# A change to a kernel

A Trainium2 kernel in raw Bass. Each change is traced through the code before it is run; then its result is given, and at the end why.

## The inputs

From the reference program:

~~~python
kernel_name = 'mk_cond_resid_d2_seqx_r8_9a8d7d'
~~~

The reference program's inputs, by name, type and shape:

~~~text
x: float32 [128, 32, 256]
itok_Bx257_0_4111: int32 [128, 257]
itok_B_37_3939: int32 [128]
itok_B_0_7: int32 [128]
fside_8xS_0: float32 [8, 32]
L0_cond_Wq: float32 [256, 256]
L0_cond_Wk: float32 [128, 256]
L0_cond_Wv: float32 [128, 256]
L0_cond_Wo: float32 [256, 256]
L0_cond_q_norm_scale: float32 [32]
L0_cond_k_norm_scale: float32 [32]
L0_cond_k_blocks: float32 [4112, 4, 16, 32]
L0_cond_v_blocks: float32 [4112, 4, 16, 32]
L1_cond_weights: float32 [8, 32, 32]
~~~

## The kernel

This version passes the check below. Parts that the changes do not touch are left out, as marked.

~~~python
from contextlib import ExitStack
import concourse.bass as bass
from concourse import mybir
ALU = mybir.AluOpType
ACT = mybir.ActivationFunctionType
AX = mybir.AxisListType.X
F32 = mybir.dt.float32
BF16 = mybir.dt.bfloat16
I32 = mybir.dt.int32
I16 = mybir.dt.int16
P = 128
B, T, D = 128, 32, 256
G, M, HD = 4, 2, 32
HALF = HD // 2
GH = G * HD
BLOCK = 16
NBLK = 257
CBLK = 16 * NBLK
WINDOW = 128
TILES = B * T // P
SEEN_AT = 7
K_SCATTERS, Q_SCATTERS = 14, 5
BT = P // T
ROW = 2 * GH
PAIR = 2
NR = 80
WIN = PAIR * NR
NSUB = 8
NW = 3
JW = WINDOW // BLOCK + 3
RB = BLOCK // PAIR
RING = 8
LAG = 1
GT = 4
NGRP = TILES // GT
SCALE = float(D) ** -0.5
EPS = 1e-6
BIG = 2.0 ** 100
MISS = 131072.0
MAGIC = 12582912.0
INV2PI = 0.15915494309189535
TWO_PI = (6.28125, 0.00193500518798828125, 3.019915981956753e-07)
HALF_PI = 1.5707963267948966
PI_IN = 3.1415925
CONST_COLS = [("iota", NBLK), ("upos", WIN), ("inv", HALF), ("jwin", JW), ("tcol", 1), ("batch", 1), ("oprow", RB), ("eps", 1),
              ("ident", P), ("dmask", T), ("blk1", P), ("bdm", BT), ("earlier", 5 * P)]
CO = {}
NCONST = 0
# ... lines 49 to 51 left out
def attention_kernel(nc, xT, x, table, p0, p0T, subj, wkvT, wqT, woT, qs, ks, cache, wsub, consts, sel4, out):
    blk_dram = nc.dram_tensor("block_scratch", [B, JW], F32, kind="Internal").ap()
    ws_dram = nc.dram_tensor("subject_scratch", [B, HD * (HD + 1)], F32, kind="Internal").ap()
    merged = nc.dram_tensor("merged_blocks", [B * NW * BLOCK, ROW], F32, kind="Internal").ap()
    mask_dram = nc.dram_tensor("mask_scratch", [TILES, T, BT, WIN], BF16, kind="Internal").ap()
    with ExitStack() as ctx:
        def sb(name, shape, dt=F32):
            return ctx.enter_context(nc.sbuf_tensor(name, shape, dt))
        def sem(name):
            return ctx.enter_context(nc.semaphore(name))
        bank = [ctx.enter_context(nc.psum_tensor(f"bank{i}", [P, 512], F32)) for i in range(8)]
# ... lines 63 to 95 left out
        gidx = sb("gidx", [NR, 2, B], I32)
        gcur = [sb(f"gcur{i}", [NR, 2, BT], I32) for i in range(2)]
# ... lines 98 to 115 left out
        mask = [sb(f"mask{i}", [P, BT, WIN], BF16) for i in range(2)]
# ... lines 117 to 132 left out
        kT, sm, pr = ([tflat[:, (2 * a + i) * 2 * WIN:(2 * a + i + 1) * 2 * WIN].rearrange("p (m w) -> p m w", m=2)
                       for i in range(2)] for a in range(3))
        nmax = [sb(f"nmax{i}", [P, M]) for i in range(2)]
        pT = [sb(f"pT{i}", [P, PAIR, M, P]) for i in range(2)]
        rsum = [sb(f"rsum{i}", [P, BT * M]) for i in range(2)]
# ... lines 138 to 145 left out
        def c(name):
            return cst[:, CO[name][0]:CO[name][1]]
# ... lines 148 to 161 left out
        mask_in = [sem(f"mask_in{i}") for i in range(2)]
# ... lines 163 to 199 left out
        win_in = [sem(f"win_in{i}") for i in range(RING)]
        gcur_done = sem("gcur_done")
        pool_passed = sem("pool_passed")
        dve_passed = sem("dve_passed")
        kt_ps = sem("kt_ps")
        kt_done = sem("kt_done")
        s_done = sem("s_done")
        sm_done = sem("sm_done")
        exp_done = sem("exp_done")
        pt_ps = sem("pt_ps")
        pt_done = sem("pt_done")
        pv_done = sem("pv_done")
        rinv_done = sem("rinv_done")
# ... lines 213 to 226 left out
        proj_bank = [(bank[a], bank[a + 1]) for a in (0, 2, 6)]
        def alone(eng, sem_):
            eng.sem_inc(sem_, 1)
        def sizes(cnt):
            heads = G if cnt < NGRP else 2 * G
            return cnt % 2, "k" if cnt < NGRP else "q", heads, GT * heads * HD, cnt % NGRP
        def rope_a(eng, cnt):
            k, w, heads, n, grp = sizes(cnt)
            eng.wait_ge(nrm_done, cnt + 1)
            if cnt >= 2:
                eng.wait_ge(rope_done, cnt - 1)
            a = nrm[:, k, 0:n].rearrange("p (t h d) -> p t h d", t=GT, h=heads)
            cc = ccss[w][0][:, grp * GT:(grp + 1) * GT, :].rearrange("p t (o d) -> p t o d", o=1)\
                .broadcast_to([P, GT, heads, HD])
            eng.tensor_tensor(ra[:, k, 0:n].rearrange("p (t h d) -> p t h d", t=GT, h=heads), a, cc, ALU.mult)\
                .then_inc(ra_done, 1)
        def runs(emit):
            def driver(eng):
                emit(0, True, False)
                with eng.Fori(1, B // 8 - 1) as it:
                    emit(it, False, False)
                emit(B // 8 - 1, False, True)
            return driver
        @block.sync
        def _(sp):
            sp.dma_start(tab_i[:, :], table).then_inc(idx_in, 16)
            sp.dma_start(p0_i[:, 0:1], p0.rearrange("(b o) -> b o", o=1)).then_inc(idx_in, 16)
            sp.dma_start(subj_i[:, :], subj.rearrange("(b o) -> b o", o=1)).then_inc(subj_in, 16)
            sp.dma_start(cst[:, :], consts).then_inc(cst_in, 16)
            def load_xt(grp):
                sp.dma_start(qT[:, grp * GT:(grp + 1) * GT, :, :], xT[:, grp * GT:(grp + 1) * GT, :, :]).then_inc(xt_in[grp], 16)
            load_xt(0)
            load_xt(1)
            sp.wait_ge(blk_rdy, 1)
            sp.dma_start(blk_dram, blkw[:, :]).then_inc(blk_stored, 16)
            sp.wait_ge(blk_stored, 16)
            sp.dma_start(wrow[:, :, :].rearrange("p b j -> p (b j)"),
                         blk_dram.rearrange("b j -> (b j)").partition_broadcast(P)).then_inc(wrow_in, 16)
            for grp in range(2, 6):
                load_xt(grp)
            sp.wait_ge(ws_got, 16)
            sp.dma_start(ws_dram, wall).then_inc(ws_stored, 16)
            sp.wait_ge(ws_stored, 16)
            for q in range(BT):
                sp.dma_start(wsg[q * HD:(q + 1) * HD, :, :],
                             ws_dram.rearrange("(i q) (c e) -> q c i e", q=BT, c=HD)[q]).then_inc(ws_in, 16)
            sp.wait_ge(blk_out[0], 16)
            for grp in range(6, NGRP):
                load_xt(grp)
            sp.wait_ge(mask_out, 16 * BT)
            def load_mask(tile, k):
                for g in range(G):
                    sp.dma_start(mask[k][g * T:(g + 1) * T, :, :].rearrange("t q w -> t (q w)"),
                                 mask_dram[bass.ds(tile, 1), :, :, :].rearrange("i t q w -> (i t) (q w)"))\
                        .then_inc(mask_in[k], 16)
            def load_x(tile, k):
                sp.dma_start(xin[k][:, :], x[bass.ts(tile, P), :]).then_inc(x_in[k], 16)
            def step(it, first, last_):
                for k in range(2):
                    tile = it * 2 + k
                    if not last_:
                        sp.wait_ge(sm_done, tile * 4 + 4)
                        load_mask(tile + 2, k)
                        sp.wait_ge(x1_done, tile + 1)
                        load_x(tile + 2, k)
                    sp.wait_ge(ob_done, tile + 1)
                    sp.dma_start(out[bass.ts(tile, P), :], ob[k][:, :]).then_inc(o_out[k], 16)
            for k in range(2):
                load_mask(k, k)
                load_x(k, k)
            runs(step)(sp)
            for k in range(2):
                sp.wait_ge(o_out[k], 16 * (TILES // 2))
        @block.gpsimd
        def _(pool):
            pool.wait_ge(subj_in, 16)
            pool.indirect_dma_start(wall, None, wsub, bass.IndirectOffsetOnAxis(ap=subj_i[:, :], axis=0),
                                    bounds_check=NSUB - 1, oob_is_err=False).then_inc(ws_got, 16)
            for i in range(2):
                pool.memset(qbd[i][:, :, :, :], 0.0).then_inc(zeroed, 1)
# ... lines 307 to 309 left out
            def fetch_blocks(i, w):
                pool.indirect_dma_start(blk_st[i], None, cache.rearrange("(r a) c -> r (a c)", a=BLOCK),
                                        bass.IndirectOffsetOnAxis(ap=blk_i[:, w:w + 1], axis=0),
                                        bounds_check=CBLK - 1, oob_is_err=False).then_inc(blk_in[i], 16)
            def store_blocks(i, w):
                pool.wait_ge(blk_in[i], 16)
                pool.dma_start(merged.rearrange("(b w o) c -> b w (o c)", w=NW, o=BLOCK)[:, w, :], blk_st[i])\
                    .then_inc(blk_out[w], 16)
# ... lines 318 to 322 left out
            def tables(w, sc_):
                cc, ss = ccss[w]
                lo_b, hi_b = (sc_[:, h * HALF:(h + 1) * HALF].rearrange("p (o d) -> p o d", o=1)
                              .broadcast_to([P, TILES, HALF]) for h in range(2))
                pool.tensor_tensor(cc[:, :, 0:HALF], cs[:, :, :], lo_b, ALU.mult)
                pool.tensor_tensor(cc[:, :, HALF:HD], cs[:, :, :], hi_b, ALU.mult)
                pool.tensor_tensor(ss[:, :, 0:HALF], minus_sn[:, :, :], hi_b, ALU.mult)
                pool.tensor_tensor(ss[:, :, HALF:HD], sn[:, :, :], lo_b, ALU.mult).then_inc(rope_rdy, 1)
# ... lines 331 to 336 left out
            def scatter(i):
                if i % GT == 0:
                    pool.wait_ge(rope_done, i // GT + 1)
                    pool.wait_ge(vcopy, 2 * (i // GT) + 2)
                pool.indirect_dma_start(merged, bass.IndirectOffsetOnAxis(ap=sidx[:, i:i + 1], axis=0), kvn[:, i, :], None,
                                        bounds_check=B * NW * BLOCK - 1, oob_is_err=False).then_inc(scat, 16)
            for w in range(NW):
                pool.wait_ge(blk_out[w], 16)
# ... lines 345 to 353 left out
            def gather_old(index, k):
                pool.indirect_dma_start(kv[k][0:NR, :, :, :].rearrange("p a b c -> p (a b c)"), None,
                                        cache.rearrange("(r a) c -> r (a c)", a=PAIR),
                                        bass.IndirectOffsetOnAxis(ap=index, axis=0),
                                        bounds_check=CBLK * RB - 1, oob_is_err=False).then_inc(old_in[k], 16)
            def gather_new(index, k):
                pool.indirect_dma_start(kv[k][0:NR, :, :, :].rearrange("p a b c -> p (a b c)"), None,
                                        merged.rearrange("(r a) c -> r (a c)", a=PAIR),
                                        bass.IndirectOffsetOnAxis(ap=index, axis=0),
                                        bounds_check=B * NW * RB - 1, oob_is_err=False).then_inc(win_in[k], 16)
            pool.wait_ge(gidx_rdy, 1)
            pool.wait_ge(zeroed, 8)
# ... lines 366 to 368 left out
            for n in range(RING - LAG):
                pool.wait_ge(old_in[n], 16)
                gather_new(gidx[:, 1, n:n + 1], n)
                if n + 4 < RING:
                    gather_old(gidx[:, 0, n + 4:n + 5], n + 4)
            def step(it, first, last_):
                for k in range(2):
                    tile = it * 2 + k
                    if not last_:
                        pool.wait_ge(gcur_done, tile + 1)
                    for j in range(4):
                        if not last_:
                            pool.wait_ge(pv_done, tile * 4 + (j + 1))
                            alone(pool, pool_passed)
                            gather_old(gcur[k][:, 0, j:j + 1], 4 * k + j)
                        if last_ and (k == 1 or j >= LAG):
                            continue
                        kn, jn = (k, j - LAG) if j >= LAG else (1 - k, j + 4 - LAG)
                        pool.wait_ge(old_in[4 * kn + jn], 16 * (it + (1 if kn > k else 2)))
                        alone(pool, pool_passed)
                        gather_new(gidx[:, 1, 4 + jn:5 + jn] if first and kn > k else gcur[kn][:, 1, jn:jn + 1], 4 * kn + jn)
            runs(step)(pool)
        @block.scalar
        def _(act):
            act.dma_start(small_i[:, 0, :], p0T).then_inc(small_in, 16)
            act.dma_start(sel4_sb[:, :], sel4).then_inc(small_in, 16)
            act.dma_start(wkv[:, :, :], wkvT.rearrange("(c p) n -> p c n", p=P)).then_inc(w_in, 16)
            act.dma_start(wq[:, :, :], wqT.rearrange("(c p) n -> p c n", p=P)).then_inc(w_in, 16)
            act.dma_start(wo[:, :, :], woT.rearrange("(m p) n -> p m n", p=P)).then_inc(w_in, 16)
            act.dma_start(qs_sb[:, :], qs.partition_broadcast(P)).then_inc(w_in, 16)
            act.dma_start(ks_sb[:, :], ks.partition_broadcast(P)).then_inc(w_in, 16)
            u2 = c("upos").rearrange("p (e n) -> p e n", e=PAIR)
            NLOW = WINDOW // PAIR
            def masks(tiles):
                for i in tiles:
                    nc.scalar.activation(mrow[:, i, :, 0:NLOW], u2[:, :, 0:NLOW], ACT.Relu, bias=lo[:, i:i + 1], scale=-BIG)
                    nc.scalar.activation(mrow[:, i, :, NLOW:NR], u2[:, :, NLOW:NR], ACT.Relu, bias=hi[:, i:i + 1], scale=BIG)\
                        .then_inc(mrow_rdy, 1)
            def store_masks():
                act.wait_ge(mrow_rdy, TILES)
                for q in range(BT):
                    act.dma_start(mask_dram[:, :, q, :].rearrange("i t w -> t i w"),
                                  mrow[q * T:(q + 1) * T, :, :, :].rearrange("p i e n -> p i (e n)")).then_inc(mask_out, 16)
            act.wait_ge(cst_in, 16)
            act.wait_ge(bounds_rdy, 1)
            masks(range(0, 8))
            act.wait_ge(ang_rdy, 1)
            nc.scalar.activation(sn[:, :, :], red[:, :, :], ACT.Sin).then_inc(sin_done, 1)
            act.wait_ge(ang_rdy, 2)
            nc.scalar.activation(cs[:, :, :], kk[:, :, :], ACT.Sin).then_inc(sin_done, 1)
            nc.scalar.activation(minus_sn[:, :, :], red[:, :, :], ACT.Sin, scale=-1.0).then_inc(sin_done, 1)
            def root(grp_cnt, k, n):
                act.wait_ge(ss_done, grp_cnt + 1)
                nc.scalar.activation(rms[:, k, 0:n], ssum[:, k, 0:n], ACT.Sqrt, bias=c("eps"), scale=1.0 / HD)\
                    .then_inc(rms_done, 1)
            def squares(cnt):
                k = cnt % 2
                for h in range(2):
                    act.wait_ge(proj_done, cnt * 2 + (h + 1))
                    if h == 0 and cnt >= 2:
                        act.wait_ge(ss_done, cnt - 1)
                    ps = proj_bank[cnt % 3][h]
                    src = ps[:, :].rearrange("p (t n) -> p t n", t=2)
                    if cnt == SEEN_AT // GT and h == 0:
                        act.wait_ge(found_ps, 1)
                    if cnt < NGRP:
                        nc.scalar.activation(sq[:, k, h * 2 * GH:(h + 1) * 2 * GH].rearrange("p (t n) -> p t n", t=2),
                                             src[:, :, 0:GH], ACT.Square).then_inc(sq_done, 1)
                        nc.scalar.activation(kvn[:, slice(cnt * GT + 2 * h, cnt * GT + 2 * h + 2), GH:ROW], src[:, :, GH:2 * GH], ACT.Copy)\
                            .then_inc(vcopy, 1)
                    else:
                        nc.scalar.activation(sq[:, k, h * 4 * GH:(h + 1) * 4 * GH], ps[:, :], ACT.Square)\
                            .then_inc(sq_done, 1)
            def evac(grp):
                for h in range(2):
                    act.wait_ge(qt_ps, 2 * grp + h + 1)
                    nc.scalar.activation(qT[:, slice(grp * GT + 2 * h, grp * GT + 2 * h + 2), :, :].rearrange("p t m q -> p (t m q)"),
                                         bank[4 + h][:, :], ACT.Copy).then_inc(qt_done, 1)
            def clear_kv(i):
                act.wait_ge(blk_out[1], 16)
                act.wait_ge(blk_out[2], 16)
                zero = c("iota")[64:P, 0:1].broadcast_to([P - 64, RING // 4 * PAIR * ROW])
                nc.scalar.activation(kv_all[64:P, i * RING // 4:(i + 1) * RING // 4, :, :, :].rearrange("p r a b c -> p (r a b c)"),
                                     zero, ACT.Copy).then_inc(zeroed, 1)
            squares(0)
            squares(1)
            masks(range(8, 14))
            for cnt in range(2 * NGRP):
                if cnt >= 2:
                    squares(cnt)
                if cnt < 6:
                    masks(range(14 + 3 * cnt, 17 + 3 * cnt))
                elif cnt == 6:
                    store_masks()
                if 8 <= cnt < 12:
                    clear_kv(cnt - 8)
                root(cnt, cnt % 2, GT * G if cnt < NGRP else GT * 2 * G)
                if cnt >= NGRP + 3:
                    evac(cnt - NGRP - 3)
            for grp in range(NGRP - 3, NGRP):
                evac(grp)
            def kt_evac(m, k):
                act.wait_ge(kt_ps, m + 1)
                nc.scalar.activation(kT[k][:, :, :].rearrange("p b (e n) -> p (b e) n", e=PAIR),
                                     bank[4][:, :].rearrange("p (b n) -> p b n", b=4)[:, :, 0:NR],
                                     ACT.Copy).then_inc(kt_done, 1)
            def make_qbd(tile, k, g):
                nc.scalar.activation(qbd[k][g * HD:(g + 1) * HD, :, :, g * T:(g + 1) * T],
                                     qT[g * HD:(g + 1) * HD, bass.ds(tile, 1), :, :].rearrange(
                                         "p o m (q t) -> p (o q) m t", q=BT), ACT.Copy, scale=-1.0).then_inc(qbd_done, 1)
            act.wait_ge(zeroed, 8)
            act.wait_ge(qt_done, NB1)
            for g in range(G):
                make_qbd(0, 0, g)
            kt_evac(0, 0)
            def step(it, first, last_):
                for j in range(8):
                    n = it * 8 + j
                    b2 = j % 2
                    act.wait_ge(sm_done, n + 1)
                    if not (first and j < 2):
                        act.wait_ge(pt_ps, n - 1)
                    if j % 4 == 0 and not first:
                        act.wait_ge(rinv_done, it * 2 + (j // 4 - 1))
                    for m in range(M):
                        col = (j % 4) * M + m
                        ins = nc.scalar.activation(pr[b2][:, m, :], sm[b2][:, m, :], ACT.Exp,
                                                   bias=nmax[b2][:, m:m + 1], scale=-1.0,
                                                   accum_out=rsum[j // 4][:, col:col + 1])
                    ins.then_inc(exp_done, 1)
                    if j % 2 == 0 and not (last_ and j == 6):
                        if not (first and j == 0):
                            act.wait_ge(s_done, n)
                        kt_evac(it * 4 + (j // 2 + 1), (j // 2 + 1) % 2)
                    if not (last_ and j >= 4):
                        if j % 4 == 0 and not (first and j == 0):
                            act.wait_ge(s_done, n)
                        for g in ((0,), (1, 2), (3,), ())[j % 4]:
                            make_qbd(it * 2 + (j // 4 + 1), (j // 4 + 1) % 2, g)
            runs(step)(act)
        @block.vector
        def _(dve):
            n_chain = [0]
            def link(ins):
                n_chain[0] += 1
                ins.then_inc(chain, 1)
                dve.wait_ge(chain, n_chain[0])
            V = nc.vector
            dve.wait_ge(small_in, 32)
            link(V.tensor_scalar(small_i[:, 1, :], small_i[:, 0, :], 1, None, ALU.bitwise_and))
            V.tensor_copy(small[:, :, :], small_i[:, :, :]).then_inc(small_rdy, 1)
            dve.wait_ge(idx_in, 32)
            V.tensor_copy(tab[:, :], tab_i[:, :])
            V.tensor_scalar(p0_i[:, 1:2], p0_i[:, 0:1], 4, None, ALU.arith_shift_right)
            link(V.tensor_scalar(p0_i[:, 2:3], p0_i[:, 0:1], BLOCK - 1, None, ALU.bitwise_and))
            V.tensor_copy(pra[:, 0:1], p0_i[:, 2:3])
            V.tensor_copy(pra[:, 1:2], p0_i[:, 1:2])
            link(V.tensor_scalar(p0_i[:, 0:1], p0_i[:, 2:3], 1, None, ALU.add))
            link(V.tensor_scalar(p0_i[:, 0:1], p0_i[:, 0:1], 1, None, ALU.arith_shift_right))
            V.tensor_copy(pra[:, 2:3], p0_i[:, 0:1])
            dve.wait_ge(cst_in, 16)
            link(V.tensor_scalar(slot[:, :], c("jwin"), pra[:, 1:2], 0.0, ALU.add, ALU.max))
            link(V.tensor_scalar(slot[:, :], slot[:, :], float(NBLK - 1), None, ALU.min))
            for j in range(JW):
                link(V.scalar_tensor_tensor(junk[:, :], c("iota"), slot[:, j:j + 1], tab[:, :], ALU.is_equal, ALU.mult,
                                            accum_out=blkw[:, j:j + 1]))
            V.tensor_copy(blk_i[:, :], blkw[:, JW - NW:JW]).then_inc(blk_rdy, 1)
            dve.wait_ge(small_ps, 1)
            ps = bank[4]
            V.tensor_scalar(pos[:, :], ps[:, 0:TILES], c("tcol"), None, ALU.add)
            link(V.tensor_scalar(par[:, :], ps[:, TILES:2 * TILES], 1.0, None, ALU.mult))
            link(V.scalar_tensor_tensor(nlo[:, :], ps[:, 0:TILES], -128.0, par[:, :], ALU.add, ALU.add))
            V.tensor_scalar(nlo2[:, :], par[:, :], c("tcol"), -1.0, ALU.subtract, ALU.add)
            link(V.tensor_scalar(hi[:, :], par[:, :], -1.0, c("tcol"), ALU.mult, ALU.add))
            V.tensor_scalar(hi[:, :], hi[:, :], 128.0, -BIG, ALU.add, ALU.mult)
            link(V.tensor_tensor(nlo[:, :], nlo[:, :], nlo2[:, :], ALU.min))
            link(V.tensor_scalar(lo[:, :], nlo[:, :], -BIG, None, ALU.mult))
            dve.sem_inc(bounds_rdy, 1)
# ... lines 547 to 549 left out
            def reduced(dest, shift):
                link(V.tensor_scalar(kk[:, :, :], ang[:, :, :], INV2PI, shift / (2 * 3.141592653589793), ALU.mult, ALU.add))
                link(V.tensor_scalar(kk[:, :, :], kk[:, :, :], MAGIC, None, ALU.add))
                link(V.tensor_scalar(kk[:, :, :], kk[:, :, :], MAGIC, None, ALU.subtract))
                link(V.scalar_tensor_tensor(dest[:, :, :], kk[:, :, :], -TWO_PI[0], ang[:, :, :], ALU.mult, ALU.add))
                link(V.scalar_tensor_tensor(dest[:, :, :], kk[:, :, :], -TWO_PI[1], dest[:, :, :], ALU.mult, ALU.add))
                link(V.scalar_tensor_tensor(dest[:, :, :], kk[:, :, :], -TWO_PI[2], dest[:, :, :], ALU.mult, ALU.add))
# ... lines 557 to 560 left out
            link(V.tensor_scalar(cs[:, :, :], cs[:, :, :], HALF_PI, PI_IN, ALU.add, ALU.min))
            V.tensor_scalar(kk[:, :, :], cs[:, :, :], -PI_IN, None, ALU.max).then_inc(ang_rdy, 1)
            dve.wait_ge(w_in, 80)
            for sc_ in (qs_sb, ks_sb):
# ... lines 565 to 626 left out
            def sums(cnt):
                k, _, heads, n, grp = sizes(cnt)
                dve.wait_ge(sq_done, 2 * cnt + 2)
                V.tensor_reduce(ssum[:, k, 0:GT * heads], sq[:, k, 0:n].rearrange("p (a d) -> p a d", d=HD), AX, ALU.add)\
                    .then_inc(ss_done, 1)
            def invert(cnt):
                k, _, heads, _, _ = sizes(cnt)
                dve.wait_ge(rms_done, cnt + 1)
                V.reciprocal(rin[:, k, 0:GT * heads], rms[:, k, 0:GT * heads]).then_inc(rin_done, 1)
            def norm(cnt):
                k, _, heads, n, grp = sizes(cnt)
                dve.wait_ge(rin_done, cnt + 1)
                for h in range(2):
                    src = proj_bank[cnt % 3][h][:, :].rearrange("p (t a d) -> p t a d", t=2, d=HD)[:, :, 0:heads, :]
                    rv = rin[:, k, h * 2 * heads:(h + 1) * 2 * heads].rearrange("p (t a o) -> p t a o", t=2, o=1)\
                        .broadcast_to([P, 2, heads, HD])
                    ins = V.tensor_tensor(nrm[:, k, h * n // 2:(h + 1) * n // 2].rearrange("p (t a d) -> p t a d", t=2, d=HD),
                                          src, rv, ALU.mult)
                ins.then_inc(nrm_done, 1)
            def rope_b(cnt):
                k, w, heads, n, grp = sizes(cnt)
                if grp == 0:
                    dve.wait_ge(rope_rdy, 1 + cnt // NGRP)
                dve.wait_ge(nrm_done, cnt + 1)
                v4 = nrm[:, k, 0:n].rearrange("p (t a d) -> p t a d", t=GT, d=HD)
                o4 = rb[:, k, 0:n].rearrange("p (t a d) -> p t a d", t=GT, d=HD)
                ss = ccss[w][1][:, grp * GT:(grp + 1) * GT, :].rearrange("p t (o d) -> p t o d", o=1)
                for h in range(2):
                    ins = V.tensor_tensor(o4[:, :, :, h * HALF:(h + 1) * HALF], v4[:, :, :, (1 - h) * HALF:(2 - h) * HALF],
                                          ss[:, :, :, h * HALF:(h + 1) * HALF].broadcast_to([P, GT, heads, HALF]), ALU.mult)
                ins.then_inc(rb_done, 1)
            def roped(cnt):
                k, _, heads, n, grp = sizes(cnt)
                dve.wait_ge(rb_done, cnt + 1)
                dve.wait_ge(ra_done, cnt + 1)
                if cnt < NGRP:
                    dest = kvn[:, grp * GT:(grp + 1) * GT, 0:GH]
                else:
                    if grp >= 2:
                        dve.wait_ge(qt_ps, 2 * grp - 2)
                    dest = qr[:, k, :, :, :].rearrange("p t m q -> p t (m q)")
                V.tensor_tensor(dest, ra[:, k, 0:n].rearrange("p (t n) -> p t n", t=GT),
                                rb[:, k, 0:n].rearrange("p (t n) -> p t n", t=GT), ALU.add).then_inc(rope_done, 1)
            dve.wait_ge(blk_out[0], 16)
            sums(0)
            for cnt in range(2 * NGRP):
# ... lines 673 to 683 left out
                if cnt == 0:
                    dve.wait_ge(dst_ps, 1)
                    V.tensor_copy(sidx[:, :], bank[5][:, 128:128 + TILES]).then_inc(sidx_rdy, 1)
                elif cnt == 4:
                    gather_rows()
                elif cnt == 8:
                    dve.wait_ge(rows_ps, 1)
                    V.tensor_copy(gidx[:, :, :].rearrange("p s b -> p (s b)"), bank[4][0:NR, 0:2 * B]).then_inc(gidx_rdy, 1)
            roped(2 * NGRP - 1)
            def pt_evac(n, k, free):
                dve.wait_ge(pt_ps, n + 1)
                if free is not None:
                    dve.wait_ge(pv_done, free)
                V.tensor_copy(pT[k][0:NR, :, :, :].rearrange("p e m q -> p (e m q)"), bank[2 + k][0:NR, :])\
                    .then_inc(pt_done, 1)
            def diag(tile, k):
                dve.wait_ge(exp_done, tile * 4 + 4)
                V.reciprocal(rinv[:, :], rsum[k][:, :]).then_inc(rinv_done, 1)
                dve.wait_ge(rinv_done, tile + 1)
                V.tensor_tensor(rdiag[:, :, :], c("dmask").rearrange("p (o t) -> p o t", o=1).broadcast_to([P, BT * M, T]),
                                rinv[:, :].rearrange("p (n o) -> p n o", o=1).broadcast_to([P, BT * M, T]), ALU.mult)\
                    .then_inc(rdiag_done, 1)
            def rbc_copy(tile):
                dve.wait_ge(pv_done, tile * 4 + 4)
                dve.wait_ge(r_done, tile + 1)
                V.tensor_copy(rbc[:, :, :].rearrange("p a t -> p (a t)"), bank[5][:, 256:512]).then_inc(rbc_done, 1)
            def normed(tile, k, wait_wo):
                rbc_copy(tile)
                dve.wait_ge(rbc_done, tile + 1)
                if wait_wo:
                    dve.wait_ge(wo_done, tile)
                V.tensor_tensor(oT[:, :, :, :].rearrange("p m b t -> p b m t"),
                                bank[5][:, 0:256].rearrange("p (b m t) -> p b m t", b=BT, m=M),
                                rbc[:, :, :].rearrange("p (b m) t -> p b m t", b=BT), ALU.mult).then_inc(on_done, 1)
            def residual(tile, k, it2):
                dve.wait_ge(wo_done, tile + 1)
                dve.wait_ge(x_in[k], it2)
                V.tensor_tensor(x1[k][:, :], bank[6][:, 0:D], xin[k][:, :], ALU.add).then_inc(x1_done, 1)
            def result(tile, k, stored):
                dve.wait_ge(l1_done, tile + 1)
                if stored is not None:
                    dve.wait_ge(o_out[k], stored)
                V.scalar_tensor_tensor(ob[k][:, :], bank[7][:, 0:D], wsg[:, bass.ds(tile, 1), HD:HD + 1].rearrange("p o d -> p (o d)"),
                                       x1[k][:, :], ALU.add, ALU.add).then_inc(ob_done, 1)
            def step(it, first, last_):
                for j in range(8):
                    n = it * 8 + j
                    b2 = j % 2
                    if j % 4 == 0:
                        dve.wait_ge(mask_in[j // 4], it * 64 + 64)
                    dve.wait_ge(s_done, n + 1)
                    if not (first and j < 2):
                        dve.wait_ge(exp_done, n - 1)
                    alone(dve, dve_passed)
                    for m in range(M):
                        ins = V.tensor_tensor_reduce(out=sm[b2][:, m, :], in0=bank[b2][:, m * WIN:(m + 1) * WIN],
                                                     in1=mask[j // 4][:, j % 4, :],
                                                     scale=SCALE, scalar=3.0e38, op0=ALU.add, op1=ALU.min,
                                                     accum_out=nmax[b2][:, m:m + 1])
                    ins.then_inc(sm_done, 1)
                    if j % 4 == 1 and not last_:
                        for q in range(BT):
                            dve.wait_ge(win_in[j - 1 + q], 16 * (it + 1))
                        alone(dve, dve_passed)
                        V.tensor_copy(gcur[j // 4][:, :, :], gidx[:, :, bass.ds(it * 8 + (4 * (j // 4) + RING), 4)])\
                            .then_inc(gcur_done, 1)
                    tl = it * 2 + (j // 4 - 1)
                    tk = (j // 4 + 1) % 2
                    tail = not (first and j < 4)
                    if j % 4 == 0 and tail:
                        diag(tl, tk)
                        make_wbd(tl, tk, not (isinstance(it, int) and tl <= 1))
                    if not (first and j == 0):
                        pt_evac(n - 1, (j - 1) % 2, None if first and j <= 2 else n - 2)
                    if not tail or j % 4 == 0:
                        continue
                    if j % 4 == 1:
                        normed(tl, tk, not (first and j < 8 and j // 4 == 1))
                    elif j % 4 == 2:
                        residual(tl, tk, 16 * (it + 1) if j > 4 else 16 * it)
                    else:
                        result(tl, tk, None if first else (16 * it if j > 4 else 16 * (it - 1)) if not isinstance(it, int)
                               else max(0, 16 * it if j > 4 else 16 * (it - 1)) or None)
            def make_wbd(tile, k, used):
                if used:
                    dve.wait_ge(l1_done, tile - 1)
                w = wsg[:, bass.ds(tile, 1), 0:HD].broadcast_to([P, BT, HD])
                m = c("bdm").rearrange("p (q o) -> p q o", o=1).broadcast_to([P, BT, HD])
                V.tensor_tensor(wbd[k][:, :, :], w, m, ALU.mult).then_inc(wbd_done, 1)
            dve.wait_ge(zeroed, 8)
            dve.wait_ge(ws_in, 16 * BT)
            step(0, True, False)
            step(1, False, False)
            with dve.Fori(2, B // 8 - 1) as it:
                step(it, False, False)
            step(B // 8 - 1, False, True)
            tl = TILES - 1
            diag(tl, 1)
            pt_evac(B - 1, 1, B - 2)
            make_wbd(tl, 1, True)
            normed(tl, 1, True)
            residual(tl, 1, 16 * (TILES // 2))
            result(tl, 1, 16 * (TILES // 2 - 1))
        @block.tensor
        def _(pe):
            mm = nc.tensor.matmul
            pe.wait_ge(small_rdy, 1)
            mm(bank[4][:, 0:2 * TILES], sel4_sb[:, :], small[:, :, :].rearrange("q a i -> q (a i)"),
               start=True, stop=True).then_inc(small_ps, 1)
            pe.wait_ge(w_in, 80)
            def project(cnt):
                w = wkv if cnt < NGRP else wq
                pe.wait_ge(xt_in[cnt % NGRP], 16)
                if cnt >= 3:
                    pe.wait_ge(nrm_done, cnt - 2)
                    pe.wait_ge(vcopy, 2 * min(cnt - 2, NGRP))
                    pe.wait_ge(sq_done, 2 * (cnt - 2))
                for h in range(2):
                    for t2 in range(2):
                        for c_ in range(2):
                            ins = mm(proj_bank[cnt % 3][h][:, t2 * 2 * GH:(t2 + 1) * 2 * GH],
                                     qT[:, cnt % NGRP * GT + 2 * h + t2, c_, :], w[:, c_, :],
                                     start=(c_ == 0), stop=(c_ == 1))
                    ins.then_inc(proj_done, 1)
            def q_transposes(grp, k):
                pe.wait_ge(rope_done, NGRP + grp + 1)
                for h in range(2):
                    if grp >= 1:
                        pe.wait_ge(qt_done, 2 * grp - 1 + h)
                    for t2 in range(2):
                        for m in range(M):
                            ins = nc.tensor.transpose(bank[4 + h][:, (t2 * M + m) * P:(t2 * M + m + 1) * P],
                                                      qr[:, k, 2 * h + t2, m, :], ident)
                    ins.then_inc(qt_ps, 1)
# ... lines 818 to 820 left out
            for w in range(NW):
                for w2 in range(NW):
                    ins = mm(bank[5][:, w * (BLOCK + 1):(w + 1) * (BLOCK + 1)], same[:, w2, w, :], cover[:, w2, :],
                             start=(w2 == 0), stop=(w2 == NW - 1))
            ins.then_inc(lost_ps, 1)
            pe.wait_ge(names_rdy, 1)
            pe.wait_ge(seen_rdy, 1)
            for j in range(JW):
                for w2 in range(NW):
                    ins = mm(bank[4][:, 128 + 3 * j:131 + 3 * j], seen[:, w2, j, :], names[:, w2, :],
                             start=(w2 == 0), stop=(w2 == NW - 1))
            ins.then_inc(found_ps, 1)
# ... lines 833 to 846 left out
            for grp in range(NGRP - 3, NGRP):
                q_transposes(grp, grp % 2)
            def keys_t(slots, landed, free):
                if free is not None:
                    pe.wait_ge(kt_done, free)
                for i, s in enumerate(slots):
                    pe.wait_ge(win_in[s], landed)
                    for e in range(PAIR):
                        ins = nc.tensor.transpose(bank[4][:, (i * PAIR + e) * P:(i * PAIR + e + 1) * P],
                                                  kv[s][:, e, 0, :], ident)
                ins.then_inc(kt_ps, 1)
            def scores(j, n, pair, tile, free):
                pe.wait_ge(kt_done, pair + 1)
                pe.wait_ge(qbd_done, tile * G + G)
                if free is not None:
                    pe.wait_ge(sm_done, free)
                for m in range(M):
                    ins = mm(bank[j % 2][:, m * WIN:(m + 1) * WIN], qbd[(j // 4) % 2][:, j % 4, m, :],
                             kT[(j // 2) % 2][:, j % 2, :], start=True, stop=True)
                ins.then_inc(s_done, 1)
            def pv(n, j, free):
                k = j % 2
                pe.wait_ge(pt_done, n)
                if free is not None:
                    pe.wait_ge(on_done, free)
                for e in range(PAIR):
                    for g in range(G):
                        ins = mm(bank[5][g * HD:(g + 1) * HD, (j % 4) * 64:(j % 4) * 64 + 64],
                                 kv[j][:, e, 1, g * HD:(g + 1) * HD], pT[k][:, e, :, g * T:(g + 1) * T],
                                 start=(e == 0), stop=(e == PAIR - 1))
                ins.then_inc(pv_done, 1)
            def recips(tile, free):
                pe.wait_ge(rdiag_done, tile + 1)
                if free:
                    pe.wait_ge(on_done, tile)
                mm(bank[5][:, 256:512], c("blk1"), rdiag[:, :, :].rearrange("p a t -> p (a t)"),
                   start=True, stop=True).then_inc(r_done, 1)
            def out_proj(tile, free):
                pe.wait_ge(on_done, tile + 1)
                if free:
                    pe.wait_ge(x1_done, tile)
                for m in range(M):
                    ins = mm(bank[6][:, 0:D], oT[:, m, :, :].rearrange("p b t -> p (b t)"), wo[:, m, :],
                             start=(m == 0), stop=(m == M - 1))
                ins.then_inc(wo_done, 1)
            def subject(tile, k, free):
                pe.wait_ge(x1_done, tile + 1)
                pe.wait_ge(wbd_done, tile + 1)
                if free:
                    pe.wait_ge(ob_done, tile)
                mm(bank[7][:, 0:D], wbd[k][:, :, :].rearrange("p a b -> p (a b)"), x1[k][:, :],
                   start=True, stop=True).then_inc(l1_done, 1)
            pe.wait_ge(qt_done, NB1)
            pe.wait_ge(zeroed, 8)
            keys_t((0, 1), 16, None)
            scores(0, 0, 0, 0, None)
            def step(it, first, last_):
                for j in range(8):
                    n = it * 8 + j
                    tl = it * 2 + (j // 4 - 1)
                    tk = (j // 4 + 1) % 2
                    tail = not (first and j < 4)
                    if j % 4 != 1 and not (first and j == 0):
                        pv(n, (j - 1) % 8, None)
                    if not (last_ and j == 7):
                        scores((j + 1) % 8, n + 1, it * 4 + (j + 1) // 2, it * 2 + (j + 1) // 4, None if first and j < 1 else n)
                    pe.wait_ge(exp_done, n + 1)
                    if not (first and j < 2):
                        pe.wait_ge(pt_done, n - 1)
                    for e in range(PAIR):
                        for m in range(M):
                            ins = nc.tensor.transpose(bank[2 + j % 2][0:NR, (e * M + m) * P:(e * M + m + 1) * P],
                                                      pr[j % 2][:, m, e * NR:(e + 1) * NR], ident)
                    ins.then_inc(pt_ps, 1)
                    if j % 2 == 0 and not (last_ and j == 6):
                        keys_t(((j + 2) % 8, (j + 3) % 8), 16 * (it + 1) if j < 6 else 16 * (it + 2), it * 4 + (j // 2 + 1))
                    if tail and j % 4 == 0:
                        recips(tl, not (first and j == 4))
                    if j % 4 == 1:
                        pv(n, (j - 1) % 8, tl + 1 if tail else None)
                    if tail and j % 4 == 1:
                        out_proj(tl, not (first and j == 5))
                    if tail and j % 4 == 2:
                        subject(tl, tk, not (first and j == 6))
            runs(step)(pe)
            tl = TILES - 1
            recips(tl, True)
            pv(B, 7, None)
            out_proj(tl, True)
            subject(tl, 1, True)
def host_constants():
    import numpy as np
    v = {}
    p = np.arange(P)
    v["iota"] = np.tile(np.arange(NBLK), (P, 1))
    v["upos"] = np.tile((np.arange(PAIR)[:, None] + PAIR * np.arange(NR)[None, :]).ravel(), (P, 1))
    freq = np.float32(1) / np.power(np.float32(10000), np.arange(HALF, dtype=np.float32) / np.float32(HALF))
    v["inv"] = np.tile(freq, (P, 1))
    v["jwin"] = np.tile(np.arange(JW) - WINDOW // BLOCK, (P, 1))
    v["tcol"] = (p % T)[:, None]
    v["batch"] = p[:, None]
    v["oprow"] = np.tile(np.arange(RB), (P, 1))
    v["eps"] = np.full((P, 1), EPS)
    v["ident"] = np.eye(P)
    v["dmask"] = (p % T)[:, None] == np.arange(T)[None, :]
    v["blk1"] = (p // T)[:, None] == (p // HD)[None, :]
    v["bdm"] = (p // T)[:, None] == np.arange(BT)[None, :]
    v["earlier"] = np.concatenate([p[None, :] <= p[:, None]] * 2 + [p[None, :] < p[:, None]] * 3, axis=1)
    consts = np.concatenate([np.asarray(v[n], np.float32) for n, _ in CONST_COLS], axis=1)
    sel4 = (np.arange(BT)[:, None] == (p // T)[None, :]).astype(np.float32)
    return np.ascontiguousarray(consts), sel4
def kernel(x, itok_Bx257_0_4111, itok_B_37_3939, itok_B_0_7, fside_8xS_0, L0_cond_Wq, L0_cond_Wk, L0_cond_Wv,
# ... lines 959 to 973 left out
    ins = {
        "xT": xf.reshape(TILES, P, 2, P).transpose(3, 0, 2, 1), "x": xf, "table": a(itok_Bx257_0_4111), "p0": a(itok_B_37_3939),
        "p0T": a(itok_B_37_3939).reshape(TILES, BT).T, "subj": a(itok_B_0_7),
        "wkvT": wkv, "wqT": wq, "woT": wo, "qs": a(L0_cond_q_norm_scale), "ks": a(L0_cond_k_norm_scale),
        "cache": cache, "wsub": wsub, "consts": consts, "sel4": sel4,
    }
    nc = bacc.Bacc("TRN2", target_bir_lowering=False, num_devices=1)
    arrays, args = {}, []
    for name, v in ins.items():
        v = np.ascontiguousarray(v)
        arrays[f"in_{name}"] = v
        args.append(nc.dram_tensor(f"in_{name}", v.shape, mybir.dt.from_np(v.dtype), kind="ExternalInput").ap())
    out = nc.dram_tensor("out", (B * T, D), F32, kind="ExternalOutput").ap()
# ... lines 987 to 990 left out
~~~

## The check

Each version is built for the chip and then run in the instruction-level simulator with its race detector on. The run must end, and the outputs must be finite and agree with the reference within bounds. A version can fail by a data race, a semaphore race, a deadlock, NaN or inf, wrong values, a read of memory that it has not written, or a refusal by the build. The simulator fills memory that was never written with NaN and refuses most reads of bytes that still belong to an earlier tile.

## Change 1, to the kernel above

~~~diff
--- before.py
+++ after.py
@@ -478,33 +478,38 @@
                                          "p o m (q t) -> p (o q) m t", q=BT), ACT.Copy, scale=-1.0).then_inc(qbd_done, 1)
             act.wait_ge(zeroed, 8)
             act.wait_ge(qt_done, NB1)
+            def exps(n, j, waits):
+                act.wait_ge(sm_done, n + 1)
+                if waits:
+                    act.wait_ge(pt_ps, n - 1)
+                for m in range(M):
+                    col = (j % 4) * M + m
+                    ins = nc.scalar.activation(pr[j % 2][:, m, :], sm[j % 2][:, m, :], ACT.Exp,
+                                               bias=nmax[j % 2][:, m:m + 1], scale=-1.0,
+                                               accum_out=rsum[j // 4][:, col:col + 1])
+                ins.then_inc(exp_done, 1)
             for g in range(G):
                 make_qbd(0, 0, g)
+            for g in range(2):
+                make_qbd(1, 1, g)
             kt_evac(0, 0)
+            exps(0, 0, False)
             def step(it, first, last_):
                 for j in range(8):
                     n = it * 8 + j
-                    b2 = j % 2
-                    act.wait_ge(sm_done, n + 1)
-                    if not (first and j < 2):
-                        act.wait_ge(pt_ps, n - 1)
-                    if j % 4 == 0 and not first:
-                        act.wait_ge(rinv_done, it * 2 + (j // 4 - 1))
-                    for m in range(M):
-                        col = (j % 4) * M + m
-                        ins = nc.scalar.activation(pr[b2][:, m, :], sm[b2][:, m, :], ACT.Exp,
-                                                   bias=nmax[b2][:, m:m + 1], scale=-1.0,
-                                                   accum_out=rsum[j // 4][:, col:col + 1])
-                    ins.then_inc(exp_done, 1)
                     if j % 2 == 0 and not (last_ and j == 6):
                         if not (first and j == 0):
                             act.wait_ge(s_done, n)
                         kt_evac(it * 4 + (j // 2 + 1), (j // 2 + 1) % 2)
-                    if not (last_ and j >= 4):
-                        if j % 4 == 0 and not (first and j == 0):
-                            act.wait_ge(s_done, n)
-                        for g in ((0,), (1, 2), (3,), ())[j % 4]:
-                            make_qbd(it * 2 + (j // 4 + 1), (j // 4 + 1) % 2, g)
+                    if not (last_ and j == 7):
+                        if j % 4 == 3 and not (first and j == 3):
+                            act.wait_ge(rinv_done, it * 2 + (j // 4))
+                        exps(n + 1, (j + 1) % 8, not (first and j == 0))
+                    ahead = j // 4 + (2 if j % 4 >= 2 else 1)
+                    if not (last_ and ahead >= 2):
+                        if j % 4 == 2:
+                            act.wait_ge(s_done, n + 2)
+                        make_qbd(it * 2 + ahead, ahead % 2, (j + 2) % 4)
             runs(step)(act)
         @block.vector
         def _(dve):
@@ -725,45 +730,43 @@
                     dve.wait_ge(o_out[k], stored)
                 V.scalar_tensor_tensor(ob[k][:, :], bank[7][:, 0:D], wsg[:, bass.ds(tile, 1), HD:HD + 1].rearrange("p o d -> p (o d)"),
                                        x1[k][:, :], ALU.add, ALU.add).then_inc(ob_done, 1)
+            def masked(n, j, tile_loads, waits):
+                if tile_loads is not None:
+                    dve.wait_ge(mask_in[j // 4], tile_loads)
+                dve.wait_ge(s_done, n + 1)
+                if waits:
+                    dve.wait_ge(exp_done, n - 1)
+                alone(dve, dve_passed)
+                for m in range(M):
+                    ins = V.tensor_tensor_reduce(out=sm[j % 2][:, m, :], in0=bank[j % 2][:, m * WIN:(m + 1) * WIN],
+                                                 in1=mask[j // 4][:, j % 4, :],
+                                                 scale=SCALE, scalar=3.0e38, op0=ALU.add, op1=ALU.min,
+                                                 accum_out=nmax[j % 2][:, m:m + 1])
+                ins.then_inc(sm_done, 1)
             def step(it, first, last_):
                 for j in range(8):
                     n = it * 8 + j
-                    b2 = j % 2
-                    if j % 4 == 0:
-                        dve.wait_ge(mask_in[j // 4], it * 64 + 64)
-                    dve.wait_ge(s_done, n + 1)
-                    if not (first and j < 2):
-                        dve.wait_ge(exp_done, n - 1)
-                    alone(dve, dve_passed)
-                    for m in range(M):
-                        ins = V.tensor_tensor_reduce(out=sm[b2][:, m, :], in0=bank[b2][:, m * WIN:(m + 1) * WIN],
-                                                     in1=mask[j // 4][:, j % 4, :],
-                                                     scale=SCALE, scalar=3.0e38, op0=ALU.add, op1=ALU.min,
-                                                     accum_out=nmax[b2][:, m:m + 1])
-                    ins.then_inc(sm_done, 1)
-                    if j % 4 == 1 and not last_:
-                        for q in range(BT):
-                            dve.wait_ge(win_in[j - 1 + q], 16 * (it + 1))
-                        alone(dve, dve_passed)
-                        V.tensor_copy(gcur[j // 4][:, :, :], gidx[:, :, bass.ds(it * 8 + (4 * (j // 4) + RING), 4)])\
-                            .then_inc(gcur_done, 1)
                     tl = it * 2 + (j // 4 - 1)
                     tk = (j // 4 + 1) % 2
                     tail = not (first and j < 4)
-                    if j % 4 == 0 and tail:
-                        diag(tl, tk)
+                    if not (last_ and j == 7):
+                        masked(n + 1, (j + 1) % 8, (it * 64 + 64 if j == 3 else it * 64 + 128) if j % 4 == 3 else None,
+                               not (first and j == 0))
+                    if j % 4 == 1 and not last_:
+                        V.tensor_copy(gcur[j // 4][:, :, :], gidx[:, :, bass.ds(it * 8 + (4 * (j // 4) + RING), 4)])\
+                            .then_inc(gcur_done, 1)
+                    pt_evac(n, j % 2, None if first and j <= 1 else n - 1)
+                    if j % 4 == 3:
+                        diag(tl + 1, j // 4)
+                    if tail and j % 4 == 0:
+                        normed(tl, tk, not (first and j == 4))
+                    if tail and j % 4 == 1:
                         make_wbd(tl, tk, not (isinstance(it, int) and tl <= 1))
-                    if not (first and j == 0):
-                        pt_evac(n - 1, (j - 1) % 2, None if first and j <= 2 else n - 2)
-                    if not tail or j % 4 == 0:
-                        continue
-                    if j % 4 == 1:
-                        normed(tl, tk, not (first and j < 8 and j // 4 == 1))
-                    elif j % 4 == 2:
+                    if tail and j % 4 == 2:
                         residual(tl, tk, 16 * (it + 1) if j > 4 else 16 * it)
-                    else:
-                        result(tl, tk, None if first else (16 * it if j > 4 else 16 * (it - 1)) if not isinstance(it, int)
-                               else max(0, 16 * it if j > 4 else 16 * (it - 1)) or None)
+                    if j % 4 == 0 and not (first and j == 0) and not (first and j == 4):
+                        result(tl - 1, 1 - tk, None if first else 16 * it if not isinstance(it, int)
+                               else max(0, 16 * (it - 1)) or None)
             def make_wbd(tile, k, used):
                 if used:
                     dve.wait_ge(l1_done, tile - 1)
@@ -772,16 +775,16 @@
                 V.tensor_tensor(wbd[k][:, :, :], w, m, ALU.mult).then_inc(wbd_done, 1)
             dve.wait_ge(zeroed, 8)
             dve.wait_ge(ws_in, 16 * BT)
+            masked(0, 0, 64, False)
             step(0, True, False)
             step(1, False, False)
             with dve.Fori(2, B // 8 - 1) as it:
                 step(it, False, False)
             step(B // 8 - 1, False, True)
             tl = TILES - 1
-            diag(tl, 1)
-            pt_evac(B - 1, 1, B - 2)
+            result(tl - 1, 0, 16 * (TILES // 2 - 1))
+            normed(tl, 1, True)
             make_wbd(tl, 1, True)
-            normed(tl, 1, True)
             residual(tl, 1, 16 * (TILES // 2))
             result(tl, 1, 16 * (TILES // 2 - 1))
         @block.tensor
@@ -899,17 +902,13 @@
             pe.wait_ge(qt_done, NB1)
             pe.wait_ge(zeroed, 8)
             keys_t((0, 1), 16, None)
-            scores(0, 0, 0, 0, None)
+            for n in range(2):
+                scores(n, n, 0, 0, None)
             def step(it, first, last_):
                 for j in range(8):
                     n = it * 8 + j
-                    tl = it * 2 + (j // 4 - 1)
-                    tk = (j // 4 + 1) % 2
-                    tail = not (first and j < 4)
-                    if j % 4 != 1 and not (first and j == 0):
-                        pv(n, (j - 1) % 8, None)
-                    if not (last_ and j == 7):
-                        scores((j + 1) % 8, n + 1, it * 4 + (j + 1) // 2, it * 2 + (j + 1) // 4, None if first and j < 1 else n)
+                    if j % 2 == 0 and not (last_ and j == 6):
+                        keys_t(((j + 2) % 8, (j + 3) % 8), 16 * (it + 1) if j < 6 else 16 * (it + 2), it * 4 + (j // 2 + 1))
                     pe.wait_ge(exp_done, n + 1)
                     if not (first and j < 2):
                         pe.wait_ge(pt_done, n - 1)
@@ -918,19 +917,21 @@
                             ins = nc.tensor.transpose(bank[2 + j % 2][0:NR, (e * M + m) * P:(e * M + m + 1) * P],
                                                       pr[j % 2][:, m, e * NR:(e + 1) * NR], ident)
                     ins.then_inc(pt_ps, 1)
-                    if j % 2 == 0 and not (last_ and j == 6):
-                        keys_t(((j + 2) % 8, (j + 3) % 8), 16 * (it + 1) if j < 6 else 16 * (it + 2), it * 4 + (j // 2 + 1))
-                    if tail and j % 4 == 0:
-                        recips(tl, not (first and j == 4))
-                    if j % 4 == 1:
-                        pv(n, (j - 1) % 8, tl + 1 if tail else None)
+                    tl = it * 2 + (j // 4 - 1)
+                    tk = (j // 4 + 1) % 2
+                    tail = not (first and j < 4)
+                    if not (first and j == 0):
+                        pv(n, (j - 1) % 8, tl + 1 if tail and j % 4 == 1 else None)
+                    if not (last_ and j >= 6):
+                        scores((j + 2) % 8, n + 2, it * 4 + (j + 2) // 2, it * 2 + (j + 2) // 4, n + 1)
                     if tail and j % 4 == 1:
                         out_proj(tl, not (first and j == 5))
-                    if tail and j % 4 == 2:
-                        subject(tl, tk, not (first and j == 6))
+                    if j % 4 == 3:
+                        if tail:
+                            subject(tl, tk, not (first and j == 7))
+                        recips(tl + 1, tail)
             runs(step)(pe)
             tl = TILES - 1
-            recips(tl, True)
             pv(B, 7, None)
             out_proj(tl, True)
             subject(tl, 1, True)
~~~

### Trace

1. The hunks in order.
 - ACT prologue: `exps` factored out; `make_qbd(1, 1, g)` for g 0,1 and `exps(0, 0, False)` added. Touches qbd[1], pr, sm, nmax, rsum, exp_done.
 - ACT step: `kt_evac` first, then `exps(n + 1)`, then one `make_qbd` per j. Waits on s_done, rinv_done, pt_ps.
 - DVE: `masked` factored out and run one block ahead. Four `win_in` waits removed before the gcur copy. `pt_evac(n)`, `diag`, `normed`, `make_wbd` and `result` moved. `result` gets a new count on o_out.
 - DVE prologue and epilogue: `masked(0, 0, 64, False)`; the last result of tile 30 moves to the end.
 - PE: scores two blocks ahead, `keys_t` at the top of a step, `pv` at every j, `subject` and `recips` at j%4 == 3. Banks 0 to 7.

2. qbd on ACT. `ahead = j // 4 + (2 if j % 4 >= 2 else 1)` and g = (j+2)%4. Trip 0: j=0,1 give tile 1 g 2,3; j=2..5 give tile 2 g 0,1,2,3; j=6,7 give tile 3 g 0,1. With the prologue, every tile gets four increments. Can tile 2 overwrite qbd[0] while tile 0 is scored? At j=2, `act.wait_ge(s_done, n + 2)` is 4, so blocks 0..3 are scored. At j=6 it is 8. In a middle trip it=5, j=2 gives 44, the blocks through 43 of tile 10. On trip 15, `ahead >= 2` stops after tile 31. Closed by that wait.

3. kT and bank 4. `kt_evac` of pair (n+2)/2 waits s_done n; the earlier readers of that kT are blocks n-2 and n-1, so n is enough. `keys_t` waits kt_done equal to its pair index, so bank 4 has been emptied. Pair 1 has a fresh kT[1].

4. Scores and masks. `scores((j + 2) % 8, n + 2, ..., n + 1)` needs sm_done n+1, so masked(n) has read that bank. `masked(n+1)` waits exp_done n, so exps(n-1) has left sm, and nmax with it. mask_in for the next block: j=3 takes mask[1] at it*64+64; j=7 takes mask[0] at it*64+128, which is 64 per fill times it+2. Both agree with four DMAs per fill.

5. The removed win_in waits. Can DVE overwrite gcur[0] while a gather still reads its indices? At j=1, masked(it*8+2) waited s_done it*8+3. That score needs kt_done for pair it*4+1, which needs `keys_t` on slots 2,3 at 16*(it+1); slots 0,1 were waited for earlier on PE. At j=5 slots 6,7 follow the same way. The four new gathers, and the old gathers before them, have completed. The order is transitive and closes through `pe.wait_ge(win_in[s], landed)`.

6. pr, pT, rsum. `exps(n+1)` waits pt_ps n, so block n-1 has been transposed. `pt_evac(n, ..., n-1)` waits pv of block n-2, the last user of pT[n%2]. The transposes wait pt_done n-1, so the bank for n-2 is evacuated. rsum for tile T needs rinv_done T-1; at j=3 that is it*2 for T=it*2+1, at j=7 it*2+1 for T=it*2+2. Closed.

7. Bank 5. `recips(T)` at j%4 == 3 waits rdiag_done T+1 and, after tile 0, on_done T. DVE reads the bank in `normed(T)` only after pv_done 4T+4 and r_done T+1. PE's next write, `pv` at j%4 == 1, waits on_done T+1. The start flag of the recips matmul clears has_written bits, not data, as the Trainium skill's PSUM page states, and each pv group closes before it. No bank overlap with DVE follows.

8. Tail tiles. Is wbd[k] free? `make_wbd` waits l1_done tile-1 after tiles 0 and 1, covering subject(tile-2). `residual(tl)` writes x1[tk], whose former reader result(tl-2) ran at j%4 == 0 of the preceding tile. Its x_in counts are 16*it for tile 2it-1 and 16*(it+1) for tile 2it, matching the loads. `subject` waits ob_done tl, so bank 7 has been read.

9. The SP engine. For tile R it waits `ob_done, tile + 1`, then stores `ob[k]` with o_out[k] += 16. So the store of tile R can begin only after result(R). Mask of tile T+1 is issued in SP's turn T-1, after result(T-2), which DVE does at the first block of tile T. masked for T+1 comes at j%4 == 3 of tile T, so the later result does not itself close a cycle.

10. The o_out count in `result`. The call is `result(tl - 1, 1 - tk, None if first else 16 * it if not isinstance(it, int) else max(0, 16 * (it - 1)) or None)`. At j=0, R = 2*it-2, k=0; at j=4, R = 2*it-1, k=1. Reusing ob[k] needs the store of R-2. Stores of that parity through R-2 number it-1, so the count needed is 16*(it-1).
 - it=0: no result is called at j=0 or j=4.
 - it=1 is a Python int: max(0, 0) or None gives None. R=0 and R=1 need no earlier store. Fits.
 - it=15 is an int: 16*14 = 224 for R=28. Fits.
 - The Fori over 2..14 has a non-int it: the middle branch gives 16*it, one store more than needed.

11. The first Fori trip, it=2, j=0: R=2, k=0, `dve.wait_ge(o_out[k], stored)` asks o_out[0] >= 32. Only tile 0 has been stored in slot 0, giving 16. The next increment is tile 2's store, and SP guards it with ob_done >= 3. ob_done is 2 after result(0) and result(1); the third increment belongs to the result now waiting. Could another DMA raise o_out[0]? Its only printed increment is SP's output store. DVE waits for SP and SP for DVE.

12. Could the previous expression have meant the same thing? It used 16*it only for j > 4, where tile 2*it was finished: stores of parity 0 before it number it. The new calls finish tiles 2*it-2 and 2*it-1, so the larger number no longer fits. The int branch of the same expression uses 16*(it-1), which confirms the mismatch.

13. Does anything fail earlier? Trip 0: PE j=3 does recips(0), DVE j=4 normed(0), PE j=5 out_proj(0), PE j=7 subject(0). Trip 1: DVE j=0 result(0). Each wait has its producer ahead of it. New operands are old ones under new indices, so no new legality issue appears. Lines left out do not touch these counts.

14. Weighing: steps 2 to 9 close without a race. Step 11 is a cycle on every schedule, met at block 16. The forecast is that the kernel hangs, DVE waiting on o_out[0] for 32 while SP waits on ob_done for 3.

Verdict before the run: it deadlocks (chance of passing: 2 in 100).

### Result

The version deadlocked.

~~~text
DeadlockException: Deadlock detected!
simulate(): machine quiescent with 5 timeline(s) still parked — deadlock:
  Core 0: DVE waits for SP, SP waits for DVE.
  The program has branches, so an instruction said to be still to come may never run.
  Core 0: DVE is stuck at I-3144 (FusedRegOps, just before kernel.py:731): o_out0 (Sem201) is 16 and must be >= 32. SP I-144 (DMACopy, kernel.py:293) would add 16, but comes 1 instruction after I-3122, where SP is stuck; 1 more instruction would add to it.
  Core 0: SP is stuck at I-3122 (FusedRegOps, just before kernel.py:293): ob_done (Sem196) is 2 and must be >= 3. DVE I-1803 (TensorScalarPtr, kernel.py:731) would add 1, but comes 1 instruction after I-3144, where DVE is stuck; 5 more instructions would add to it.
  Core 0: PE is stuck at I-2705 (EventSemaphore, just before kernel.py:917): exp_done (Sem184) is 18 and must be >= 19. ACT I-969 (Activation, kernel.py:487) adds 1 on each pass of its loop, and ACT is stuck in that loop at I-987; 14 more instructions would add to it.
  Core 0: ACT is stuck at I-987 (RegisterAlu, just before kernel.py:487): sm_done (Sem183) is 18 and must be >= 19. DVE I-3201 (ISA, kernel.py:741) adds 1 on each pass of its loop, and DVE is stuck in that loop at I-3144; 14 more instructions would add to it.
  Core 0: PL is stuck at I-3128 (FusedRegOps, just before kernel.py:355): gcur_done (Sem177) is 4 and must be >= 5. DVE I-1821 (TensorCopy, kernel.py:756) would add 1, but comes 9 instructions after I-3144, where DVE is stuck; 1 more instruction would add to it.
~~~

## Trying a fix

Steps 10 and 11 found it. DVE I-3144 wants o_out0 at 32 and has 16; SP I-3122 wants ob_done at 3 and has 2. PE, ACT and PL wait behind DVE. The loop branch's `16 * it` in `result` must become `16 * (it - 1)`.

~~~diff
--- before.py
+++ after.py
@@ -766,5 +766,5 @@
                         residual(tl, tk, 16 * (it + 1) if j > 4 else 16 * it)
                     if j % 4 == 0 and not (first and j == 0) and not (first and j == 4):
-                        result(tl - 1, 1 - tk, None if first else 16 * it if not isinstance(it, int)
+                        result(tl - 1, 1 - tk, None if first else 16 * (it - 1) if not isinstance(it, int)
                                else max(0, 16 * (it - 1)) or None)
             def make_wbd(tile, k, used):
~~~

At it=2 both calls now ask for 16, which the stores of tiles 0 and 1 supply; in general it-1 stores of that parity precede tile R, and store R follows the wait through `ob_done`. So neither the cycle nor a reuse of `ob[k]` in flight remains. The main risk is a fault that block 16 hid: the removed `win_in` waits, or bank 5 under the new order. Both appear closed through PE's waits, so a pass is likely. Chance of passing: 88 in 100.

The patched version passed the check.

The pass confirms that `16 * (it - 1)` lets every trip end with agreeing outputs; the patched version was not run on a chip. The patch cures the fault: `result` still waits for the store of the tile two earlier, so no protection of `ob[k]` and no part of the change is given up. No other printed place needs mending: the epilogue's two calls already ask for 16 * (TILES // 2 - 1) = 240.

## Why change 1 failed

The rule is that a wait guarding slot reuse may count only stores that do not depend on the waiting instruction; it follows from the code's counts. Before the change, `result` was given `16 * it` only at `j > 4`, where the finished tile was 2*it and it earlier stores existed. On a chip the wait could not be met either: the Trainium skill's page on debugging hangs lists unsatisfiable semaphore waits as a cause (not run).

The trace in hindsight. The trace's forecast was right, by the true cause, and steps 10 and 11 decided it.

Step 7 is false, if it means the next write after `recips(T)`, where it says "PE's next write, `pv` at j%4 == 1, waits on_done T+1". After `recips(T)` at j%4 == 3, the next bank 5 write is the `pv` at j%4 == 0, for block 4T+3, with no on_done wait. It is ordered because `rbc_copy` waits pv_done 4T+4, so the step's conclusion stands. For the same reason "each pv group closes before it" holds only for the tile's first three blocks: the group of block 4T+3 opens after `recips(T)`, which is harmless because no group is open when either one starts.

Step 13's "Lines left out do not touch these counts" is a guess; the message bears it out for o_out0 and ob_done. The patched version keeps the removed `win_in` waits out and passes, which agrees with step 5 in the simulator.

To carry over. When a software pipeline shifts which tile a loop trip finishes, recount each slot-reuse wait from that tile, separately for the unrolled trips and for the `Fori` branch, and check that the awaited store does not depend on the waiting instruction.
